# A change to a kernel

A Trainium2 kernel in raw Bass. Each change is traced through the code before it is run; then its result is given, and at the end why.

## The inputs

The reference program's inputs, by name, type and shape:

~~~text
x: float32 [32, 256, 384]
adj: float32 [32, 256, 256]
L0_gnn_Wl: float32 [2, 384, 384]
L0_gnn_bl: float32 [2, 384]
L0_gnn_Ws: float32 [2, 384, 384]
L0_gnn_bs: float32 [2, 384]
L0_gnn_Wr: float32 [2, 384, 384]
L0_gnn_br: float32 [2, 384]
L0_gnn_ln_w: float32 [2, 384]
L0_gnn_ln_b: float32 [2, 384]
L1_gnn_Wq: float32 [384, 384]
L1_gnn_bq: float32 [384]
L1_gnn_Wk: float32 [384, 384]
L1_gnn_bk: float32 [384]
L1_gnn_Wv: float32 [384, 384]
L1_gnn_bv: float32 [384]
L1_gnn_beta: float32 []
~~~

## The kernel

This version passes the check below.

~~~python
from contextlib import ExitStack
import numpy as np
import concourse.bass as bass
from concourse import mybir
F32 = mybir.dt.float32
F32R = mybir.dt.float32r
BF16 = mybir.dt.bfloat16
F16 = mybir.dt.float16
ALU = mybir.AluOpType
ACT = mybir.ActivationFunctionType
AX = mybir.AxisListType
P = 128
NH = 12
VP = 3
SLOTS = 3
EPS_GRAPH = 1e-12
EPS_NORM = 1e-5
EPS_ATTN = 1e-10
MASKED = -9000000000000000.0
BIG = 3.0e38
PARTS = ((0, 0), (0, 1), (1, 0))
HEADS = (0, 4, 8, 9, 1, 5, 2, 6, 10, 11, 3, 7)
ORDER = {
    "pe": """
        turn_y.0-1 attend.5-1 weights.7-1 turn_y.1-1 scores.9-1 a_mix.0-1 attend.6-1 scores.10-1 attend.7-1
        turn_y.2-1 weights.8-1 a_mix.1-1 q.0 weights.9-1 scores.11-1 q.1 q.2 attend.8-1 k.0 weights.10-1 k.1
        turn_h.0 attend.9-1 k.2 weights.11-1 turn_h.1 attend.10-1 v.0 turn_h.2 v.1 attend.11-1 b_scores.0
        b_proj.0 turn_x.0 b_proj.1 turn_x.1 b_proj.2 b_proj.3 b_turn.0 turn_x.2 scores.0 b_proj.4 scores.1
        b_proj.5 weights.0 scores.2 a_scores.0 scores.3 weights.1 b_mix.0 scores.4 attend.0 attend.1 weights.2
        b_mix.1 a_proj.0 scores.5 weights.3 attend.2 a_turn.0 a_proj.1 a_proj.2 attend.3 weights.4 scores.6
        a_proj.3 scores.7 weights.5 a_proj.4 weights.6 attend.4 a_proj.5 scores.8""",
    "act": """
        turn_y.0-1 scores.8-1 weights.7-1 turn_y.1-1 scores.9-1 turn_y.2-1 weights.8-1 scores.10-1 q.0
        weights.9-1 q.1 h_norm.0 q.2 scores.11-1 k.0 weights.10-1 turn_h.0 k.1 k.2 turn_h.1 weights.11-1
        turn_h.2 v.0 v.1 b_proj.0 turn_x.0 b_scores.0 b_proj.1 turn_x.1 b_proj.2 c_norm.0 turn_x.2 b_proj.3
        b_turn.0 scores.0 c_store.0 scores.1 b_proj.4 b_proj.5 weights.0 scores.2 weights.1 scores.3 weights.2
        scores.4 a_scores.0 b_norm.0 a_proj.0 a_turn.0 weights.3 b_apply.0 a_proj.1 scores.5 weights.4
        scores.6 a_proj.2 a_proj.3 weights.5 a_proj.4 b_norm2.0 weights.6 scores.7 a_proj.5""",
    "dve": """
        scores.8-1 turn_y.0-1 a_proj.5-1 attend.5-1 scores.9-1 weights.7-1 turn_y.1-1 a_mix.0-1 scores.10-1
        turn_y.2-1 attend.7-1 weights.8-1 a_mix.1-1 h_norm.0 q.0 scores.11-1 weights.9-1 q.1 q.2 h_apply.0 k.0
        weights.10-1 attend.9-1 turn_h.0 k.1 k.2 turn_h.1 weights.11-1 turn_h.2 attend.11-1 c_sum.0 v.0 v.1
        b_scores.0 c_stat.0 b_proj.0 turn_x.0 b_proj.1 c_stat.1 turn_x.1 b_mask.0 c_norm.0 scores.0 c_apply.0
        b_turn.0 scores.1 turn_x.2 scores.2 b_proj.4 weights.0 b_proj.5 a_scores.0 scores.3 weights.1 b_mix.0
        attend.1 scores.4 weights.2 b_mix.1 b_norm.0 a_mask.0 b_apply.0 a_proj.0 weights.3 a_turn.0 scores.5
        a_proj.1 attend.3 scores.6 weights.4 b_resid.0 b_resid.1 weights.5 b_norm2.0 scores.7 a_proj.4 b_out.0
        weights.6""",
    "pool": """
        q.0 c_sum.0 v.0 v.1 b_turn.0 q.2 b_apply.0 a_turn.0""",
}
SPLITS = {
    "act": """
        a_scores.0 a_scores.0 a_scores.0 a_scores.0 a_scores.0 a_scores.0 a_scores.0 a_scores.0 a_scores.0
        a_proj.1 a_proj.1 a_proj.2 a_proj.2 a_proj.3 a_proj.3 a_proj.4 a_proj.4 a_proj.5
        b_proj.0 b_proj.1 b_proj.2 b_proj.3 b_proj.4 b_proj.5 a_proj.1 a_proj.2 a_proj.3""",
    "dve": """
        a_mask.0 a_mask.0 a_mask.0 a_mask.0 a_mask.0 a_mask.0 a_mask.0 a_mask.0 a_mask.0
        a_proj.1 a_proj.1 a_proj.1 a_proj.1 a_proj.4 a_proj.4 a_proj.4 a_proj.4 a_proj.5
        b_turn.0 b_turn.0 b_proj.4 b_proj.5 b_proj.5 a_mask.0 a_proj.1 a_proj.4 a_proj.4""",
}
STAGE_D = ("c_sum", "c_stat", "c_norm", "c_apply", "c_store")
STAGE_C = ("q", "k", "v", "scores", "weights", "attend")
def schedule(engine, t, batches):
    steps = []
    for word in ORDER[engine].split():
        step, _, late = word.partition("-")
        name, k = step.split(".")
        if name in STAGE_D:
            stage = 3
        elif name in STAGE_C:
            stage = 2
        else:
            stage = 0 if name.startswith("a_") or name == "turn_x" else 1
        at = t - int(late or 0)
        if 0 <= at - stage < batches:
            steps.append((name, int(k), at))
    return steps
def graph_attention_kernel(nc, x, adj, wl, ws, wr, bl, bs, br, ln_w, ln_b,
                           wq, wk, wv, bq, bk, bv, beta, out):
    NB, S, D = x.shape
    NT = S // P
    NC = D // P
    HD = D // NH
    HPG = P // HD
    LAYERS = wl.shape[0]
    TEMPER = float(D) ** -0.5
    SCALE = float(HD) ** -0.5
    assert NT == 2 and NC == 3 and LAYERS == 2 and HD == 32
    x_v = x.rearrange("b (i p) d -> b p i d", p=P)
    adj_v = adj.rearrange("b (i p) j -> b p i j", p=P)
    out_v = out.rearrange("b (i p) d -> b p i d", p=P)
    with ExitStack() as ctx:
        def sb(name, shape, dt=F32):
            return ctx.enter_context(nc.sbuf_tensor(name, shape, dt))
        def bank(name):
            return ctx.enter_context(nc.psum_tensor(name, [P, 512], F32))
        def sem(name):
            return ctx.enter_context(nc.semaphore(name))
        w_graph = [[sb(f"w_graph{l}{p}", [P, NC, 3, D], F32R) for p in "hl"] for l in range(LAYERS)]
        w_qkv = [sb(f"w_qkv{p}", [P, NC, 3, D], F32R) for p in "hl"]
        bias_rows = sb("bias_rows", [P, 3, D], F32R)
        pick_bias = [sb(f"pick_bias{l}", [P, P], F32R) for l in range(LAYERS)]
        ident = sb("ident", [P, P])
        q_bias = sb("q_bias", [P, NC])
        k_bias = sb("k_bias", [P, NC])
        v_bias = sb("v_bias", [P, D])
        g1_col = sb("g1_col", [P, NC])
        b1_col = sb("b1_col", [P, NC])
        g2_row = sb("g2_row", [P, D])
        b2_row = sb("b2_row", [P, D])
        beta_col = sb("beta_col", [P, 1])
        x_in = sb("x_in", [P, NT, D])
        adj_in = sb("adj_in", [P, NT, S])
        hT_ac = [sb(f"hT_ac{p}", [P, NC, S], F32R) for p in "hl"]
        hT_b = [sb(f"hT_b{p}", [P, NC, S], F32R) for p in "hl"]
        expu = sb("expu", [P, NT, S])
        attT = [sb(f"attT{p}", [P, NT, S], F32R) for p in "hl"]
        up = [sb(f"up{p}", [P, NT, P], F32R) for p in "hl"]
        low = [sb(f"low{p}", [P, NT, P], F32R) for p in "hl"]
        hlr = [sb(f"hlr{p}", [P, NT, 2, D], F32R) for p in "hl"]
        self_part = sb("self_part", [P, NT, D])
        mixed = sb("mixed", [P, NT, D])
        normed = sb("normed", [P, NT, D])
        diag_tmp = sb("diag_tmp", [P, NT, P], BF16)
        y_in = sb("y_in", [P, NT, D])
        res = sb("res", [P, NT, D])
        bias_adj = sb("bias_adj", [P, NT, S])
        qk_hi = sb("qk_hi", [P, 2, NC, S], F32R)
        qk_lo = sb("qk_lo", [P, 2, NC, S], F32R)
        q_st = sb("q_st", [P, NH, S], F32R)
        k_st = sb("k_st", [P, NH, S], F32R)
        v_parts = sb("v_parts", [P, NT, NH, VP, HD], BF16)
        v_rest = sb("v_rest", [P, NT, D])
        neg_adj = v_rest[:, :, 0:S]
        masked = sb("masked", [P, NT, S])
        prob = sb("prob", [P, 2, NT, S])
        pT_hi = sb("pT_hi", [P, 2, NT, S], F16)
        pT_lo = sb("pT_lo", [P, 2, NT, S], F16)
        result = sb("result", [P, NT, D])
        att = result[:, :, :].rearrange("p i (h d) -> p i h d", h=NH)
        negmax = sb("negmax", [P, NT])
        ubias = sb("ubias", [P, NT])
        zsum = sb("zsum", [P, NT])
        ssum = sb("ssum", [P, NT])
        diag = sb("diag", [P, NT])
        inv_s = {k: sb(f"inv_s_{k}", [P, NT]) for k in "ab"}
        hmin = sb("hmin", [P, NT, NH])
        hsum = sb("hsum", [P, NT, NH])
        hinv = sb("hinv", [P, NT, NH])
        norms = ("a", "b", "y", "c")
        stats = {k: sb(f"stats_{k}", [P, NT, 6]) for k in norms}
        mv = {k: sb(f"mv_{k}", [P, NT, 2]) for k in norms}
        var = {k: sb(f"var_{k}", [P, NT]) for k in "ab"}
        var.update({k: mv[k][:, :, 1] for k in "yc"})
        eps = {"a": EPS_GRAPH, "b": EPS_GRAPH, "y": EPS_NORM, "c": EPS_NORM}
        shift = sb("shift", [P, NT])
        inv_s2 = {k: sb(f"inv_s2_{k}", [P, NT]) for k in "ab"}
        eps_col = {EPS_GRAPH: sb("eps_graph", [P, 1]), EPS_NORM: sb("eps_norm", [P, 1])}
        lnv = {k: sb(f"lnv_{k}", [P, NT]) for k in norms}
        y0 = {k: sb(f"y0_{k}", [P, NT]) for k in norms}
        tmp = {k: sb(f"tmp_{k}", [P, NT]) for k in norms}
        rstd = {k: sb(f"rstd_{k}", [P, NT]) for k in norms}
        def flat(ap):
            return ap.rearrange("p i j -> p (i j)")[:, 0:D]
        staging = [flat(prob[:, 0, :, :]), flat(prob[:, 1, :, :]), flat(bias_adj[:, :, :])]
        staging += [y_in[:, i, :] for i in range(NT)] + [flat(masked[:, :, :])]
        staging += [buf[:, i, :] for buf in (res, result, v_rest) for i in range(NT)]
        BATCH = 3 * NC
        bank_w = [bank("bank_w0"), bank("bank_w1")]
        bank_u = bank("bank_u")
        bank_t = bank("bank_t")
        bank_m = bank("bank_m")
        bank_s = bank("bank_s")
        bank_p = bank("bank_p")
        bank_o = bank("bank_o")
        s_setup = sem("s_setup")
        s_const = sem("s_const")
        s_stage = [sem(f"s_stage{n}") for n in range(3)]
        s_w_hi, s_split = sem("s_w_hi"), sem("s_split")
        s_pool_c = sem("s_pool_c")
        s_xa, s_xb = sem("s_xa"), sem("s_xb")
        s_adj = {k: sem(f"s_adj_{k}") for k in "abc"}
        s_tx_pe, s_tx_hi, s_tx_lo = sem("s_tx_pe"), sem("s_tx_hi"), sem("s_tx_lo")
        s_th_pe, s_th_f, s_th_lo = sem("s_th_pe"), sem("s_th_f"), sem("s_th_lo")
        s_ty_pe, s_ty_hi, s_ty_lo = sem("s_ty_pe"), sem("s_ty_hi"), sem("s_ty_lo")
        s_u, s_ub, s_exp, s_em = sem("s_u"), sem("s_ub"), sem("s_exp"), sem("s_em")
        s_proj, s_proj_hi, s_proj_rd = sem("s_proj"), sem("s_proj_hi"), sem("s_proj_rd")
        s_at, s_at_hi, s_at_lo, s_cut = sem("s_at"), sem("s_at_hi"), sem("s_at_lo"), sem("s_cut")
        s_mix, s_mix_rd = sem("s_mix"), sem("s_mix_rd")
        s_var = {k: sem(f"s_var_{k}") for k in norms}
        s_ln = {k: sem(f"s_ln_{k}") for k in norms}
        s_y0 = {k: sem(f"s_y0_{k}") for k in norms}
        s_self, s_diag = sem("s_self"), sem("s_diag")
        s_shift, s_scaled, s_affine, s_affine_mid = sem("s_shift"), sem("s_scaled"), sem("s_affine"), sem("s_affine_mid")
        s_hinv, s_csum, s_csum_mid = sem("s_hinv"), sem("s_csum"), sem("s_csum_mid")
        s_h1, s_resid, s_y = sem("s_h1"), sem("s_resid"), sem("s_y")
        s_res, s_badj = sem("s_res"), sem("s_badj")
        s_qk, s_qk_hi, s_qk_lo = sem("s_qk"), sem("s_qk_hi"), sem("s_qk_lo")
        s_stack = {k: [sem(f"s_stack_{k}{r}") for r in range(HPG)] for k in "qk"}
        s_v, s_v_hi, s_v_rd, s_v_all, s_v_mid = sem("s_v"), sem("s_v_hi"), sem("s_v_rd"), sem("s_v_all"), sem("s_v_mid")
        s_sc, s_msk, s_prob = sem("s_sc"), sem("s_msk"), sem("s_prob")
        s_pt, s_pt_hi, s_pt_lo = sem("s_pt"), sem("s_pt_hi"), sem("s_pt_lo")
        s_pv, s_att = sem("s_pv"), sem("s_att")
        s_out_ok, s_out = sem("s_out_ok"), sem("s_out")
        s_dve, s_pool = sem("s_dve"), sem("s_pool")
        def wait(eng, s, count):
            if count > 0:
                eng.wait_ge(s, count)
        STACKED = 16 * SLOTS
        def layer_a(t):
            return 2 * t
        def layer_b(t):
            return 2 * t - 1
        def run(steps, todo):
            for name, k, at in todo:
                if name in steps:
                    steps[name](at, k)
        def pipeline(eng, order, body):
            latest = max(int(word.partition("-")[2] or 0) for word in ORDER[order].split())
            anchors = SPLITS.get(order, "").split()
            for t in range(NB + 3 + latest):
                todo = []
                if order == "pool" and t < 3:
                    todo.append(("split", t, t))
                for name, k, at in schedule(order, t, NB):
                    if order == "pe" and (name, k, at) in (("b_proj", 0, 1), ("q", 0, 2)):
                        todo.append(("split", at, t))
                    todo.append((name, k, at))
                    if order == "dve" and (name, k, at) == ("turn_x", 2, 0):
                        todo.append(("constants", 0, t))
                    for piece, anchor in enumerate(anchors):
                        if anchor == f"{name}.{k}" and at == (0, 0, 1)[piece // BATCH]:
                            todo.append(("split", piece, t))
                body(t, todo)
        block = ctx.enter_context(nc.Block())
        @block.sync
        def _(sp):
            def stack(c, which):
                side = "qk".index(which)
                wait(sp, s_qk_lo, NC * (2 * c + side + 1))
                for r in range(HPG):
                    for slot in range(SLOTS):
                        part = (qk_hi, (qk_lo, qk_hi)[side], (qk_hi, qk_lo)[side])[slot]
                        sp.dma_start((q_st, k_st)[side][slot * HD:(slot + 1) * HD, r::HPG, :].bitcast(F32),
                                     part[r * HD:(r + 1) * HD, side, :, :].bitcast(F32)).then_inc(s_stack[which][r], 16)
            def body(t):
                in_a, in_b, in_c = t < NB, 1 <= t <= NB, 2 <= t <= NB + 1
                if in_c:
                    wait(sp, s_em, 2 * (layer_a(t - 1) + 1) if t <= NB
                         else 2 * (layer_b(t - 1) + 1))
                    sp.dma_start(adj_in[:, :, :], adj_v[t - 2]).then_inc(s_adj["c"], 16)
                if in_a:
                    wait(sp, s_resid, (t - 1) * NT)
                    if t == 1:
                        sp.wait_ge(s_tx_pe, NC)
                    sp.dma_start(x_in[:, :, :], x_v[t]).then_inc(s_xa, 16)
                if in_c:
                    stack(t - 2, "q")
                if in_b:
                    if in_c:
                        wait(sp, s_badj, t - 1)
                    else:
                        wait(sp, s_em, 2 * (layer_a(t - 1) + 1))
                    sp.dma_start(adj_in[:, :, :], adj_v[t - 1]).then_inc(s_adj["b"], 16)
                if t == 1:
                    load(2)
                if in_c:
                    stack(t - 2, "k")
                if in_b:
                    if in_a:
                        wait(sp, s_tx_pe, NC * (t + 1))
                    else:
                        wait(sp, s_resid, (t - 1) * NT)
                    sp.dma_start(x_in[:, :, :], x_v[t - 1]).then_inc(s_xb, 16)
                if in_a:
                    if in_b:
                        wait(sp, s_em, 2 * (layer_b(t) + 1))
                    sp.dma_start(adj_in[:, :, :], adj_v[t]).then_inc(s_adj["a"], 16)
            def load(n):
                mats = [w[n] for w in (wl, ws, wr)] if n < LAYERS else (wq, wk, wv)
                for k in range(BATCH):
                    q = BATCH * n + k
                    wait(sp, s_split, q - len(staging) + 1)
                    sp.dma_start(staging[q % len(staging)], mats[k // NC][k % NC * P:(k % NC + 1) * P, :]
                                 ).then_inc(s_stage[n], 16)
            def body_and_weights(t):
                body(t)
                if t == 0:
                    load(0)
                    load(1)
            for t in range(NB + 2):
                body_and_weights(t)
            sp.wait_ge(s_out, 16 * NB)
        @block.tensor
        def _(pe):
            def mm(dst, lhsT, rhs, start, stop):
                return nc.tensor.matmul(dst, lhsT, rhs, start=start, stop=stop)
            def turn_x(t, k):
                pe.wait_ge(s_xa, 16 * (t + 1))
                wait(pe, s_th_lo, NC * t) if k == 0 else None
                wait(pe, s_tx_lo, NC * t + k)
                for i in range(NT):
                    last = nc.tensor.transpose(bank_t[:, i * P:(i + 1) * P], x_in[:, i, k * P:(k + 1) * P], ident[:, :])
                last.then_inc(s_tx_pe, 1)
            def turn_h(t, k):
                pe.wait_ge(s_h1, NT * t)
                if k == 0:
                    wait(pe, s_ty_lo, NC * (t - 1))
                    pe.wait_ge(s_tx_lo, NC * t)
                wait(pe, s_th_lo, NC * (t - 1) + k)
                for i in range(NT):
                    last = nc.tensor.transpose(bank_t[:, i * P:(i + 1) * P], normed[:, i, k * P:(k + 1) * P], ident[:, :])
                last.then_inc(s_th_pe, 1)
            def turn_y(t, k):
                pe.wait_ge(s_y, NT * t)
                if k == 0:
                    pe.wait_ge(s_th_lo, NC * t)
                    if t != NB:
                        pe.wait_ge(s_tx_lo, NC * (t + 1))
                wait(pe, s_ty_lo, NC * (t - 1) + k)
                for i in range(NT):
                    last = nc.tensor.transpose(bank_t[:, i * P:(i + 1) * P], y_in[:, i, k * P:(k + 1) * P], ident[:, :])
                last.then_inc(s_ty_pe, 1)
            def graph_scores(n, hT, ready):
                ready()
                wait(pe, s_at_lo, n)
                for i in range(NT):
                    for c in range(NC):
                        for a, b in PARTS:
                            last = mm(bank_u[:, i * S:(i + 1) * S], hT[a][:, c, i * P:(i + 1) * P], hT[b][:, c, :],
                                      c == 0 and (a, b) == PARTS[0], c == NC - 1 and (a, b) == PARTS[-1])
                last.then_inc(s_u, 1)
            def a_scores(t, _k):
                graph_scores(layer_a(t), hT_ac, lambda: pe.wait_ge(s_tx_lo, NC * (t + 1)))
            def b_scores(t, _k):
                graph_scores(layer_b(t), hT_b, lambda: pe.wait_ge(s_th_lo, NC * t))
            def projection(n, layer, hT, j):
                m, i = j // 2, j % 2
                if j in (2, 3):
                    pe.wait_ge(s_proj_rd, 4 * n + j - 1)
                if j >= 4:
                    pe.wait_ge(s_self, 2 * n + j - 3)
                for c in range(NC):
                    for a, b in PARTS:
                        mm(bank_w[i][:, 0:D], hT[a][:, c, i * P:(i + 1) * P], w_graph[layer][b][:, c, m, :],
                           c == 0 and (a, b) == PARTS[0], False)
                mm(bank_w[i][:, 0:D], pick_bias[layer][:, :], bias_rows[:, m, :], False, True).then_inc(s_proj, 1)
            def a_proj(t, j):
                if j < 2:
                    wait(pe, s_proj_rd, 4 * layer_a(t) - 1 + j)
                if j == 0:
                    pe.wait_ge(s_tx_lo, NC * (t + 1))
                if t == 0 and j % 2 == 0:
                    pe.wait_ge(s_split, NC * (j // 2 + 1))
                projection(layer_a(t), 0, hT_ac, j)
            def b_proj(t, j):
                if j < 2:
                    wait(pe, s_proj_rd, 4 * layer_b(t) - 1 + j)
                    wait(pe, s_v_rd, NT * (t - 1) - 1 + j)
                if j == 0:
                    pe.wait_ge(s_th_lo, NC * t)
                projection(layer_b(t), 1, hT_b, j)
            def graph_turn(n):
                pe.wait_ge(s_em, 2 * (n + 1))
                for j in range(NT):
                    for i in range(NT):
                        last = nc.tensor.transpose(bank_u[:, j * S + i * P:j * S + (i + 1) * P],
                                                   expu[:, i, j * P:(j + 1) * P], ident[:, :])
                last.then_inc(s_at, 1)
            def mix(n, i):
                pe.wait_ge(s_cut, n + 1)
                pe.wait_ge(s_proj_rd, 4 * (n + 1))
                wait(pe, s_mix_rd, 2 * n + i)
                other = 1 - i
                terms = ((up, i, None, i, 0), (low, i, None, i, 1), (attT, other, i, other, i))
                count = 0
                for src, jb, ib, j, side in terms:
                    for a, b in PARTS:
                        w = src[a][:, jb, :] if ib is None else src[a][:, jb, ib * P:(ib + 1) * P]
                        last = mm(bank_m[:, 0:D], w, hlr[b][:, j, side, :], count == 0, count == 8)
                        count += 1
                last.then_inc(s_mix, 1)
            def qk(t, side, g):
                s, j = t - 2, NC * side + g
                if j == 0:
                    pe.wait_ge(s_ty_lo, NC * (t - 1))
                if j < 2:
                    last_layer = layer_b(t - 1) if t == NB + 1 else layer_a(t - 1)
                    pe.wait_ge(s_proj_rd, 4 * last_layer + 3 + j)
                else:
                    pe.wait_ge(s_qk_lo, 6 * s + j - 1)
                for c in range(NC):
                    for a, b in PARTS:
                        last = mm(bank_w[j % 2][:, 0:S], w_qkv[a][:, c, side, g * P:(g + 1) * P], hT_ac[b][:, c, :],
                                  c == 0 and (a, b) == PARTS[0], c == NC - 1 and (a, b) == PARTS[-1])
                last.then_inc(s_qk, 1)
            def v(t, i):
                s = t - 2
                pe.wait_ge(s_qk_lo, 6 * s + 5 + i)
                for c in range(NC):
                    for a, b in PARTS:
                        last = mm(bank_w[i][:, 0:D], hT_ac[a][:, c, i * P:(i + 1) * P], w_qkv[b][:, c, 2, :],
                                  c == 0 and (a, b) == PARTS[0], c == NC - 1 and (a, b) == PARTS[-1])
                last.then_inc(s_v, 1)
            def scores(t, k):
                s, h = t - 2, HEADS[k]
                if k == 0 or HEADS[k - 1] % HPG != h % HPG:
                    pe.wait_ge(s_stack["q"][h % HPG], STACKED * (s + 1))
                    pe.wait_ge(s_stack["k"][h % HPG], STACKED * (s + 1))
                wait(pe, s_msk, NT * (NH * s + k))
                for i in range(NT):
                    last = mm(bank_s[:, i * S:(i + 1) * S], q_st[0:SLOTS * HD, h, i * P:(i + 1) * P],
                              k_st[0:SLOTS * HD, h, :], True, True)
                last.then_inc(s_sc, 1)
            def weights(t, h):
                s = t - 2
                pe.wait_ge(s_prob, NT * (NH * s + h + 1))
                wait(pe, s_pt_lo, NH * s + h)
                for j in range(NT):
                    for i in range(NT):
                        last = nc.tensor.transpose(bank_p[:, j * S + i * P:j * S + (i + 1) * P],
                                                   prob[:, h % 2, i, j * P:(j + 1) * P], ident[:, :])
                last.then_inc(s_pt, 1)
            def attend(t, k):
                s, h, b = t - 2, HEADS[k], k % 2
                pe.wait_ge(s_pt_lo, NH * s + k + 1)
                if k == 0:
                    pe.wait_ge(s_v_all, NT * (s + 1))
                if b == 0:
                    wait(pe, s_att, NH // 2 * s + k // 2)
                for i in range(NT):
                    at = (2 * i + b) * VP * HD
                    for j in range(NT):
                        vp = v_parts[:, j, h, :, :].rearrange("p a d -> p (a d)")
                        mm(bank_o[:, at:at + VP * HD], pT_hi[:, b, j, i * P:(i + 1) * P], vp, j == 0, False)
                        last = mm(bank_o[:, at:at + 2 * HD], pT_lo[:, b, j, i * P:(i + 1) * P], vp[:, 0:2 * HD],
                                  False, j == NT - 1)
                last.then_inc(s_pv, 1)
            steps = {
                "split": lambda t, n: pe.wait_ge(s_setup, n + 1),
                "turn_x": turn_x, "turn_h": turn_h, "turn_y": turn_y,
                "a_scores": a_scores, "b_scores": b_scores, "a_proj": a_proj, "b_proj": b_proj,
                "a_turn": lambda t, k: graph_turn(layer_a(t)), "b_turn": lambda t, k: graph_turn(layer_b(t)),
                "a_mix": lambda t, k: mix(layer_a(t), k), "b_mix": lambda t, k: mix(layer_b(t), k),
                "q": lambda t, k: qk(t, 0, k), "k": lambda t, k: qk(t, 1, k), "v": v, "scores": scores, "weights": weights, "attend": attend,
            }
            pe.wait_ge(s_pool_c, 3)
            pipeline(pe, "pe", lambda t, todo: run(steps, todo))
        @block.scalar
        def _(act):
            nc.scalar.preload_act_table_set("natural_log_exp_and_others")
            for m, b in enumerate((bl, bs, br)):
                for half in range(2):
                    act.dma_start((self_part, self_part, mixed)[m][32 * half:32 * half + LAYERS, m % 2, :], b
                                  ).then_inc(s_const, 16)
            for col, v in ((q_bias, bq), (k_bias, bk), (g1_col, ln_w[0, :]), (b1_col, ln_b[0, :])):
                act.dma_start(col[:, :], v.rearrange("(g p) -> p g", p=P), allow_slow_non_contiguous=True
                              ).then_inc(s_const, 16)
            for row, v in ((v_bias, bv), (g2_row, ln_w[1, :]), (b2_row, ln_b[1, :]), (beta_col, beta)):
                act.dma_start(row[:, :], v.partition_broadcast(P)).then_inc(s_const, 16)
            def split(_t, piece):
                n, k = piece // BATCH, piece % BATCH
                if k == 0:
                    act.wait_ge(s_stage[n], 16 * BATCH)
                w = (w_graph[0], w_graph[1], w_qkv)[n]
                nc.scalar.activation(w[0][:, k % NC, k // NC, :], staging[piece % len(staging)], ACT.Copy).then_inc(s_w_hi, 1)
            def turn_x(t, k):
                act.wait_ge(s_tx_pe, NC * t + k + 1)
                if k == 0:
                    wait(act, s_v, NT * (t - 1))
                nc.scalar.activation(hT_ac[0][:, k, :], bank_t[:, 0:S], ACT.Copy).then_inc(s_tx_hi, 1)
            def turn_y(t, k):
                act.wait_ge(s_ty_pe, NC * (t - 1) + k + 1)
                if k == 0 and t != NB:
                    act.wait_ge(s_proj, 6 * layer_a(t) + 6)
                nc.scalar.activation(hT_ac[0][:, k, :], bank_t[:, 0:S], ACT.Copy).then_inc(s_ty_hi, 1)
            def turn_h(t, k):
                act.wait_ge(s_th_pe, NC * (t - 1) + k + 1)
                f = mixed[:, 0, 0:S] if k == 0 else (mixed[:, 1, 0:S] if k == 1 else self_part[:, 0, 0:S])
                for dst in (f, hT_b[0][:, k, :]):
                    nc.scalar.activation(dst, bank_t[:, 0:S], ACT.Relu, bias=b1_col[:, k:k + 1],
                                         scale=g1_col[:, k:k + 1]).then_inc(s_th_f, 1)
            def graph_exp(n):
                act.wait_ge(s_ub, n + 1)
                wait(act, s_at, n)
                for i in range(NT):
                    nc.scalar.activation(expu[:, i, :], bank_u[:, i * S:(i + 1) * S], ACT.Exp, bias=ubias[:, i:i + 1],
                                         scale=TEMPER, accum_out=zsum[:, i:i + 1]).then_inc(s_exp, 1)
            def proj_hi(n, j):
                m, i = j // 2, j % 2
                act.wait_ge(s_proj, 6 * n + j + 1)
                if m == 1:
                    act.wait_ge(s_diag, NT * (n + 1))
                    wait(act, s_mix_rd, 2 * n)
                    nc.scalar.activation(self_part[:, i, :], bank_w[i][:, 0:D], ACT.Copy,
                                         scale=diag[:, i:i + 1]).then_inc(s_self, 1)
                else:
                    if j == 0:
                        wait(act, s_mix, 2 * n)
                    nc.scalar.activation(hlr[0][:, i, m // 2, :], bank_w[i][:, 0:D], ACT.Copy).then_inc(s_proj_hi, 1)
            def graph_turn(n):
                act.wait_ge(s_at, n + 1)
                wait(act, s_mix, 2 * n)
                wait(act, s_cut, n)
                nc.scalar.activation(attT[0][:, :, :].rearrange("p j i -> p (j i)"), bank_u[:, :], ACT.Copy).then_inc(s_at_hi, 1)
            def root(k, index):
                act.wait_ge(s_var[k], (index + 1) * (NT if k in "yc" else 1))
                nc.scalar.activation(lnv[k][:, :], var[k] if k in "yc" else var[k][:, :], ACT.Ln,
                                     bias=eps_col[eps[k]][:, :]).then_inc(s_ln[k], 1)
                act.wait_ge(s_ln[k], index + 1)
                nc.scalar.activation(y0[k][:, :], lnv[k][:, :], ACT.Exp, scale=-0.5).then_inc(s_y0[k], 1)
            def b_apply(t, _k):
                act.wait_ge(s_shift, t)
                for i in range(NT):
                    nc.scalar.activation(normed[:, i, :], mixed[:, i, :], ACT.Identity, bias=shift[:, i:i + 1],
                                         scale=rstd["b"][:, i:i + 1]).then_inc(s_scaled, 1)
            def c_norm(t, _k):
                root("c", t - 3)
            def c_store(t, _k):
                act.wait_ge(s_out_ok, (t - 2) * NT)
                act.dma_start(out_v[t - 3], result[:, :, :]).then_inc(s_out, 16)
            def qk(t, side, g):
                s, j = t - 2, NC * side + g
                act.wait_ge(s_qk, 6 * s + j + 1)
                if g == 0:
                    for r in range(HPG):
                        wait(act, s_stack["qk"[side]][r], STACKED * s)
                nc.scalar.activation(qk_hi[:, side, g, :], bank_w[j % 2][:, 0:S], ACT.Identity,
                                     bias=(q_bias, k_bias)[side][:, g:g + 1]).then_inc(s_qk_hi, 1)
            def v(t, i):
                s = t - 2
                act.wait_ge(s_v, NT * s + i + 1)
                if i == 0:
                    wait(act, s_pv, NH * s)
                nc.scalar.activation(v_parts[:, i, :, 0, :], bank_w[i][:, 0:D].rearrange("p (h d) -> p h d", h=NH),
                                     ACT.Copy).then_inc(s_v_hi, 1)
            def scores(t, h):
                s = t - 2
                wait(act, s_pt, NH * s + max(h - 1, 0))
                for i in range(NT):
                    act.wait_ge(s_msk, NT * (NH * s + h) + i + 1)
                    nc.scalar.activation(prob[:, h % 2, i, :], masked[:, i, :], ACT.Exp, bias=hmin[:, i, h:h + 1],
                                         scale=-1.0, accum_out=hsum[:, i, HEADS[h]:HEADS[h] + 1]).then_inc(s_prob, 1)
            def weights(t, h):
                s = t - 2
                act.wait_ge(s_pt, NH * s + h + 1)
                wait(act, s_pv, NH * s + max(h - 1, 0))
                nc.scalar.activation(pT_hi[:, h % 2, :, :].rearrange("p j i -> p (j i)"), bank_p[:, :], ACT.Copy).then_inc(s_pt_hi, 1)
            steps = {
                "split": split, "turn_x": turn_x, "turn_h": turn_h, "turn_y": turn_y,
                "a_scores": lambda t, k: graph_exp(layer_a(t)), "b_scores": lambda t, k: graph_exp(layer_b(t)),
                "a_proj": lambda t, k: proj_hi(layer_a(t), k), "b_proj": lambda t, k: proj_hi(layer_b(t), k),
                "a_turn": lambda t, k: graph_turn(layer_a(t)), "b_turn": lambda t, k: graph_turn(layer_b(t)),
                "h_norm": lambda t, k: root("a", t - 1), "b_norm": lambda t, k: root("b", t - 1),
                "b_norm2": lambda t, k: root("y", t - 1), "b_apply": b_apply, "c_norm": c_norm, "c_store": c_store,
                "q": lambda t, k: qk(t, 0, k), "k": lambda t, k: qk(t, 1, k), "v": v, "scores": scores, "weights": weights,
            }
            pipeline(act, "act", lambda t, todo: run(steps, todo))
        @block.vector
        def _(dve):
            ve = nc.vector
            links = [0]
            def mark(ins):
                ins.then_inc(s_dve, 1)
                links[0] += 1
            def settle():
                dve.wait_ge(s_dve, links[0])
            def link(ins):
                mark(ins)
                settle()
            def constants(_t, _k):
                dve.wait_ge(s_pool_c, 3)
                for e, col in eps_col.items():
                    link(ve.memset(col[:, :], e))
                for l in range(LAYERS):
                    link(ve.tensor_tensor(pick_bias[l][:, :], ident[:, l:l + 1].to_broadcast([P, P]),
                                          ident[:, 32 + l:33 + l].to_broadcast([P, P]), ALU.add))
                dve.wait_ge(s_const, 16 * 14)
                for m, src in ((slice(0, 2), self_part[:, 0:2, :]), (slice(2, 3), mixed[:, 0:1, :])):
                    link(ve.tensor_copy(bias_rows[0:LAYERS, m, :], src[0:LAYERS]))
                    link(ve.tensor_copy(bias_rows[32:32 + LAYERS, m, :], src[32:32 + LAYERS]))
                    link(ve.tensor_tensor(bias_rows[32:32 + LAYERS, m, :], src[32:32 + LAYERS],
                                          bias_rows[32:32 + LAYERS, m, :], ALU.subtract))
                link(ve.tensor_scalar(beta_col[:, :], beta_col[:, :], 1.0 / SCALE, None, ALU.mult))
            def split(_t, piece):
                n, k = piece // BATCH, piece % BATCH
                w = (w_graph[0], w_graph[1], w_qkv)[n]
                dve.wait_ge(s_w_hi, piece + 1)
                ve.tensor_tensor(w[1][:, k % NC, k // NC, :], staging[piece % len(staging)],
                                 w[0][:, k % NC, k // NC, :], ALU.subtract).then_inc(s_split, 1)
                if k == BATCH - 1:
                    dve.wait_ge(s_split, piece + 1)
                    dve.sem_inc(s_setup, 1)
            def turn_x(t, k):
                dve.wait_ge(s_tx_hi, NC * t + k + 1)
                ve.tensor_tensor(hT_ac[1][:, k, :], bank_t[:, 0:S], hT_ac[0][:, k, :], ALU.subtract).then_inc(s_tx_lo, 1)
            def turn_y(t, k):
                dve.wait_ge(s_ty_hi, NC * (t - 1) + k + 1)
                ve.tensor_tensor(hT_ac[1][:, k, :], bank_t[:, 0:S], hT_ac[0][:, k, :], ALU.subtract).then_inc(s_ty_lo, 1)
            def turn_h(t, k):
                dve.wait_ge(s_th_f, 2 * (NC * (t - 1) + k + 1))
                f = mixed[:, 0, 0:S] if k == 0 else (mixed[:, 1, 0:S] if k == 1 else self_part[:, 0, 0:S])
                ve.tensor_tensor(hT_b[1][:, k, :], f, hT_b[0][:, k, :], ALU.subtract).then_inc(s_th_lo, 1)
            def graph_scores(n):
                dve.wait_ge(s_u, n + 1)
                link(ve.tensor_reduce(negmax[:, :], bank_u[:, :].rearrange("p (i j) -> p i j", i=NT), AX.X, ALU.max, negate=True))
                ve.tensor_scalar(ubias[:, :], negmax[:, :], TEMPER, None, ALU.mult).then_inc(s_ub, 1)
            def graph_mask(n, k, count):
                wait(dve, s_self, 2 * n)
                dve.wait_ge(s_adj[k], count)
                for i in range(NT):
                    dve.wait_ge(s_exp, 2 * n + i + 1)
                    ve.scalar_tensor_tensor(expu[:, i, :], expu[:, i, :], 1.0, adj_in[:, i, :], ALU.mult, ALU.mult,
                                            accum_out=ssum[:, i:i + 1]).then_inc(s_em, 1)
                dve.wait_ge(s_em, 2 * (n + 1))
                mark(ve.scalar_tensor_tensor(inv_s[k][:, :], zsum[:, :], EPS_ATTN, ssum[:, :], ALU.mult, ALU.add))
                for i in range(NT):
                    ve.scalar_tensor_tensor(diag_tmp[:, i, :], expu[:, i, i * P:(i + 1) * P], 1.0, ident[:, :],
                                            ALU.mult, ALU.mult, accum_out=diag[:, i:i + 1]).then_inc(s_diag, 1)
                settle()
                link(ve.reciprocal(inv_s[k][:, :], inv_s[k][:, :]))
                mark(ve.tensor_tensor(inv_s2[k][:, :], inv_s[k][:, :], inv_s[k][:, :], ALU.mult))
            def projection(n, j):
                m, i = j // 2, j % 2
                if m != 1:
                    dve.wait_ge(s_proj_hi, 4 * n + (j if m == 0 else j - 2) + 1)
                    ve.tensor_tensor(hlr[1][:, i, m // 2, :], bank_w[i][:, 0:D], hlr[0][:, i, m // 2, :],
                                     ALU.subtract).then_inc(s_proj_rd, 1)
            def graph_turn(n):
                dve.wait_ge(s_at_hi, n + 1)
                ve.tensor_tensor(attT[1][:, :, :].rearrange("p j i -> p (j i)"), bank_u[:, :],
                                 attT[0][:, :, :].rearrange("p j i -> p (j i)"), ALU.subtract).then_inc(s_at_lo, 1)
            def mix(n, i, k):
                dve.wait_ge(s_mix, 2 * n + i + 1)
                dve.wait_ge(s_self, 2 * (n + 1))
                ve.tensor_tensor(mixed[:, i, :], bank_m[:, 0:D], self_part[:, i, :], ALU.add).then_inc(s_mix_rd, 1)
                dve.wait_ge(s_mix_rd, 2 * n + i + 1)
                mark(ve.bn_stats(stats[k][:, i, :], mixed[:, i, :]))
            def refine(k, index, factor=None):
                v = var[k] if k in "yc" else var[k][:, :]
                y, t1, t2 = y0[k][:, :], tmp[k][:, :], rstd[k][:, :]
                dve.wait_ge(s_y0[k], index + 1)
                mark(ve.scalar_tensor_tensor(t1, v, eps[k], y, ALU.add, ALU.mult))
                if factor is not None:
                    mark(ve.tensor_tensor(t2, y, factor, ALU.mult))
                settle()
                link(ve.scalar_tensor_tensor(t1, t1, -0.5, y, ALU.mult, ALU.mult))
                link(ve.scalar_tensor_tensor(t2, t1, 1.5, y if factor is None else t2, ALU.add, ALU.mult))
            def graph_norm(k):
                settle()
                for i in range(NT):
                    mark(ve.bn_aggr(mv[k][:, i, :], stats[k][:, i, :]))
                settle()
                ve.tensor_tensor(var[k][:, :], mv[k][:, :, 1], inv_s2[k][:, :], ALU.mult).then_inc(s_var[k], 1)
            def h_apply(t, _k):
                refine("a", t - 1, inv_s["a"][:, :])
                for i in range(NT):
                    ve.tensor_scalar(normed[:, i, :], mixed[:, i, :], mv["a"][:, i, 0:1], rstd["a"][:, i:i + 1],
                                     ALU.subtract, ALU.mult).then_inc(s_h1, 1)
            def b_apply(t, _k):
                refine("b", t - 1, inv_s["b"][:, :])
                ve.scalar_tensor_tensor(shift[:, :], mv["b"][:, :, 0], -1.0, rstd["b"][:, :], ALU.mult, ALU.mult
                                        ).then_inc(s_shift, 1)
            def b_resid(t, i):
                if i == 0:
                    dve.wait_ge(s_xb, 16 * t)
                dve.wait_ge(s_affine, NT * (t - 1) + i + 1)
                ve.scalar_tensor_tensor(normed[:, i, :], normed[:, i, :], 0.0, x_in[:, i, :],
                                        ALU.max, ALU.add).then_inc(s_resid, 1)
                dve.wait_ge(s_resid, NT * (t - 1) + i + 1)
                mark(ve.bn_stats(stats["y"][:, i, :], normed[:, i, :]))
            def b_norm2(t, _k):
                settle()
                for i in range(NT):
                    ve.bn_aggr(mv["y"][:, i, :], stats["y"][:, i, :]).then_inc(s_var["y"], 1)
            def b_out(t, _k):
                refine("y", t - 1)
                if t != 1:
                    dve.wait_ge(s_res, t - 1)
                for i in range(NT):
                    ve.tensor_scalar(y_in[:, i, :], normed[:, i, :], mv["y"][:, i, 0:1], rstd["y"][:, i:i + 1],
                                     ALU.subtract, ALU.mult).then_inc(s_y, 1)
            def qk(t, side, g):
                s, j = t - 2, NC * side + g
                dve.wait_ge(s_qk_hi, 6 * s + j + 1)
                ve.scalar_tensor_tensor(qk_lo[:, side, g, :], bank_w[j % 2][:, 0:S],
                                        (q_bias, k_bias)[side][:, g:g + 1], qk_hi[:, side, g, :],
                                        ALU.add, ALU.subtract).then_inc(s_qk_lo, 1)
            def v(t, i):
                s = t - 2
                dve.wait_ge(s_v_hi, NT * s + i + 1)
                if i == 0:
                    dve.wait_ge(s_badj, s + 1)
                ve.tensor_tensor(v_rest[:, i, :].rearrange("p (h d) -> p h d", h=NH),
                                 bank_w[i][:, 0:D].rearrange("p (h d) -> p h d", h=NH),
                                 v_parts[:, i, :, 0, :], ALU.subtract).then_inc(s_v_rd, 1)
            def scores(t, h):
                s = t - 2
                dve.wait_ge(s_sc, NH * s + h + 1)
                if h == 0:
                    dve.wait_ge(s_badj, s + 1)
                wait(dve, s_prob, NT * (NH * s + h))
                for i in range(NT):
                    ve.tensor_tensor_reduce(masked[:, i, :], bank_s[:, i * S:(i + 1) * S], bias_adj[:, i, :],
                                            -SCALE, BIG, ALU.add, ALU.min, hmin[:, i, h:h + 1]).then_inc(s_msk, 1)
            def weights(t, h):
                s = t - 2
                dve.wait_ge(s_pt_hi, NH * s + h + 1)
                ve.tensor_tensor(pT_lo[:, h % 2, :, :].rearrange("p j i -> p (j i)"), bank_p[:, :],
                                 pT_hi[:, h % 2, :, :].rearrange("p j i -> p (j i)"), ALU.subtract).then_inc(s_pt_lo, 1)
            def attend(t, k):
                if k % 2 == 1:
                    s, a, b = t - 2, HEADS[k - 1], HEADS[k]
                    if k == 1:
                        wait(dve, s_out, 16 * s)
                    dve.wait_ge(s_pv, NH * s + k + 1)
                    ve.tensor_reduce(att[:, :, a:b + 1:b - a, :],
                                     bank_o[:, 0:NT * 2 * VP * HD].rearrange("p (i h a d) -> p i h d a", i=NT, h=2, a=VP),
                                     AX.X, ALU.add).then_inc(s_att, 1)
            def c_sum(t, _k):
                s = t - 3
                dve.wait_ge(s_prob, NT * NH * (s + 1))
                ve.reciprocal(hinv[:, :, :], hsum[:, :, :]).then_inc(s_hinv, 1)
            def c_stat(t, i):
                dve.wait_ge(s_csum, NT * (t - 3) + i + 1)
                mark(ve.bn_stats(stats["c"][:, i, :], result[:, i, :]))
            def c_norm(t, _k):
                settle()
                for i in range(NT):
                    ve.bn_aggr(mv["c"][:, i, :], stats["c"][:, i, :]).then_inc(s_var["c"], 1)
            def c_apply(t, _k):
                refine("c", t - 3)
                for i in range(NT):
                    ve.tensor_scalar(result[:, i, :], result[:, i, :], mv["c"][:, i, 0:1], rstd["c"][:, i:i + 1],
                                     ALU.subtract, ALU.mult).then_inc(s_out_ok, 1)
            def a_mask(t, _k):
                graph_mask(layer_a(t), "a", 16 * (t + 1))
            def b_mask(t, _k):
                graph_mask(layer_b(t), "b", 16 * t)
            steps = {
                "split": split, "constants": constants, "turn_x": turn_x, "turn_h": turn_h, "turn_y": turn_y,
                "a_scores": lambda t, k: graph_scores(layer_a(t)), "b_scores": lambda t, k: graph_scores(layer_b(t)),
                "a_mask": a_mask, "b_mask": b_mask,
                "a_proj": lambda t, k: projection(layer_a(t), k), "b_proj": lambda t, k: projection(layer_b(t), k),
                "a_turn": lambda t, k: graph_turn(layer_a(t)), "b_turn": lambda t, k: graph_turn(layer_b(t)),
                "a_mix": lambda t, k: mix(layer_a(t), k, "a"), "b_mix": lambda t, k: mix(layer_b(t), k, "b"),
                "h_norm": lambda t, k: graph_norm("a"), "b_norm": lambda t, k: graph_norm("b"),
                "h_apply": h_apply, "b_apply": b_apply, "b_resid": b_resid,
                "b_norm2": b_norm2, "b_out": b_out, "c_sum": c_sum, "c_stat": c_stat, "c_norm": c_norm, "c_apply": c_apply,
                "q": lambda t, k: qk(t, 0, k), "k": lambda t, k: qk(t, 1, k), "v": v, "scores": scores, "weights": weights, "attend": attend,
            }
            pipeline(dve, "dve", lambda t, todo: run(steps, todo))
        @block.gpsimd
        def _(pool):
            gp = nc.gpsimd
            gp.memset(bias_rows[:, :, :].bitcast(F32), 0.0).then_inc(s_pool_c, 1)
            gp.memset(ident[:, :], 1.0).then_inc(s_pool_c, 1)
            pool.wait_ge(s_pool_c, 2)
            gp.affine_select(out=ident[:, :], in_=ident[:, :], pattern=[[-1, P]], compare_op=ALU.is_equal, fill=0.0,
                             base=0, channel_multiplier=1).then_inc(s_pool_c, 1)
            pool.wait_ge(s_pool_c, 3)
            pool.wait_ge(s_setup, 1)
            def graph_turn(n):
                pool.wait_ge(s_at_lo, n + 1)
                wait(pool, s_mix, 2 * n)
                for part in range(2):
                    blocks = attT[part][:, :, :].rearrange("p j (i q) -> p (j i) q", i=NT)[:, 0::3, :]
                    for dst, sign in ((up, 1), (low, -1)):
                        ins = gp.affine_select(out=dst[part][:, :, :], in_=blocks, pattern=[[0, NT], [-sign, P]],
                                               compare_op=ALU.is_gt, fill=0.0, base=0, channel_multiplier=sign)
                ins.then_inc(s_cut, 1)
            def q(t, g):
                s = t - 2
                if g == 0:
                    pool.wait_ge(s_adj["c"], 16 * (s + 1))
                    wait(pool, s_msk, NT * NH * s)
                    wait(pool, s_v_all, NT * s)
                    gp.tensor_scalar(neg_adj[:, :, :], adj_in[:, :, :], 0.0, MASKED / SCALE, ALU.is_le, ALU.mult
                                     ).then_inc(s_pool, 1)
                    gp.tensor_scalar(bias_adj[:, :, :], adj_in[:, :, :], 0.0, beta_col[:, 0:1], ALU.max, ALU.mult
                                     ).then_inc(s_pool, 1)
                    pool.wait_ge(s_pool, 2 * (s + 1))
                    gp.tensor_tensor(bias_adj[:, :, :], bias_adj[:, :, :], neg_adj[:, :, :], ALU.add).then_inc(s_badj, 1)
                if g == 2:
                    pool.wait_ge(s_y, NT * (s + 1))
                    wait(pool, s_csum, NT * s)
                    gp.tensor_tensor(res[:, :, :], y_in[:, :, :], v_bias[:, :].unsqueeze(1).to_broadcast([P, NT, D]),
                                     ALU.add).then_inc(s_res, 1)
            def b_apply(t, _k):
                s = t - 1
                for i in range(NT):
                    pool.wait_ge(s_scaled, NT * s + i + 1)
                    gp.tensor_tensor(normed[:, i, :], normed[:, i, :], g2_row[:, :], ALU.mult).then_inc(s_affine_mid, 1)
                for i in range(NT):
                    pool.wait_ge(s_affine_mid, NT * s + i + 1)
                    gp.tensor_tensor(normed[:, i, :], normed[:, i, :], b2_row[:, :], ALU.add).then_inc(s_affine, 1)
            def c_sum(t, _k):
                s = t - 3
                pool.wait_ge(s_hinv, s + 1)
                pool.wait_ge(s_att, NH // 2 * (s + 1))
                for i in range(NT):
                    gp.tensor_tensor(att[:, i, :, :], att[:, i, :, :],
                                     hinv[:, i, :].unsqueeze(2).to_broadcast([P, NH, HD]), ALU.mult).then_inc(s_csum_mid, 1)
                for i in range(NT):
                    pool.wait_ge(s_csum_mid, NT * s + i + 1)
                    gp.tensor_tensor(result[:, i, :], result[:, i, :], res[:, i, :], ALU.add).then_inc(s_csum, 1)
            def v(t, i):
                s = t - 2
                pool.wait_ge(s_v_rd, NT * s + i + 1)
                wait(pool, s_pv, NH * s)
                rest = v_rest[:, i, :].rearrange("p (h d) -> p h d", h=NH)
                gp.tensor_copy(v_parts[:, i, :, 1, :], rest).then_inc(s_v_mid, 1)
                pool.wait_ge(s_v_mid, NT * s + i + 1)
                gp.tensor_tensor(v_parts[:, i, :, 2, :], rest, v_parts[:, i, :, 1, :], ALU.subtract).then_inc(s_v_all, 1)
            steps = {
                "a_turn": lambda t, k: graph_turn(layer_a(t)), "b_turn": lambda t, k: graph_turn(layer_b(t)),
                "q": q, "v": v, "b_apply": b_apply, "c_sum": c_sum,
                "split": lambda t, n: pool.wait_ge(s_setup, n + 1),
            }
            pipeline(pool, "pool", lambda t, todo: run(steps, todo))
_WEIGHTS_T = ("L0_gnn_Wl", "L0_gnn_Ws", "L0_gnn_Wr")
_INS = ["x", "adj", "L0_gnn_Wl", "L0_gnn_Ws", "L0_gnn_Wr", "L0_gnn_bl", "L0_gnn_bs", "L0_gnn_br",
        "L0_gnn_ln_w", "L0_gnn_ln_b", "L1_gnn_Wq", "L1_gnn_Wk", "L1_gnn_Wv", "L1_gnn_bq", "L1_gnn_bk",
        "L1_gnn_bv", "L1_gnn_beta"]
def kernel(**inputs):
    import concourse.bacc as _bacc
    from concourse.bass_utils import run_bass_kernel_spmd as _run
    nc = _bacc.Bacc("TRN2", target_bir_lowering=False, num_devices=1)
    arrays, args = {}, []
    for name in _INS:
        a = np.asarray(inputs[name])
        if name in _WEIGHTS_T:
            a = a.transpose(0, 2, 1)
        if a.ndim == 0:
            a = a.reshape(1)
        a = np.ascontiguousarray(a)
        arrays[f"in_{name}"] = a
        args.append(nc.dram_tensor(f"in_{name}", a.shape, mybir.dt.from_np(a.dtype), kind="ExternalInput").ap())
    shape = arrays["in_x"].shape
    args.append(nc.dram_tensor("out_0", shape, F32, kind="ExternalOutput").ap())
    graph_attention_kernel(nc, *args)
    r = _run(nc, [arrays], core_ids=[0])
    return r.results[0]["out_0"]
~~~

## The check

Each version is built for the chip and then run in the instruction-level simulator with its race detector on. The run must end, and the outputs must be finite and agree with the reference within bounds. A version can fail by a data race, a semaphore race, a deadlock, NaN or inf, wrong values, a read of memory that it has not written, or a refusal by the build. The simulator fills memory that was never written with NaN and refuses most reads of bytes that still belong to an earlier tile.

## Change 1, to the kernel above

~~~diff
--- before.py
+++ after.py
@@ -476,15 +476,13 @@
                 nc.scalar.activation(hT_ac[0][:, k, :], bank_t[:, 0:S], ACT.Copy).then_inc(s_ty_hi, 1)
             def turn_h(t, k):
                 act.wait_ge(s_th_pe, NC * (t - 1) + k + 1)
-                f = mixed[:, 0, 0:S] if k == 0 else (mixed[:, 1, 0:S] if k == 1 else self_part[:, 0, 0:S])
-                for dst in (f, hT_b[0][:, k, :]):
+                for dst in (hT_b[0][:, k, :], bank_t[:, 0:S]):
                     nc.scalar.activation(dst, bank_t[:, 0:S], ACT.Relu, bias=b1_col[:, k:k + 1],
                                          scale=g1_col[:, k:k + 1]).then_inc(s_th_f, 1)
             def graph_exp(n):
                 act.wait_ge(s_ub, n + 1)
-                wait(act, s_at, n)
-                for i in range(NT):
-                    nc.scalar.activation(expu[:, i, :], bank_u[:, i * S:(i + 1) * S], ACT.Exp, bias=ubias[:, i:i + 1],
+                for i in range(NT):
+                    nc.scalar.activation(bank_u[:, i * S:(i + 1) * S], bank_u[:, i * S:(i + 1) * S], ACT.Exp, bias=ubias[:, i:i + 1],
                                          scale=TEMPER, accum_out=zsum[:, i:i + 1]).then_inc(s_exp, 1)
             def proj_hi(n, j):
                 m, i = j // 2, j % 2
@@ -599,18 +597,18 @@
                 ve.tensor_tensor(hT_ac[1][:, k, :], bank_t[:, 0:S], hT_ac[0][:, k, :], ALU.subtract).then_inc(s_ty_lo, 1)
             def turn_h(t, k):
                 dve.wait_ge(s_th_f, 2 * (NC * (t - 1) + k + 1))
-                f = mixed[:, 0, 0:S] if k == 0 else (mixed[:, 1, 0:S] if k == 1 else self_part[:, 0, 0:S])
-                ve.tensor_tensor(hT_b[1][:, k, :], f, hT_b[0][:, k, :], ALU.subtract).then_inc(s_th_lo, 1)
+                ve.tensor_tensor(hT_b[1][:, k, :], bank_t[:, 0:S], hT_b[0][:, k, :], ALU.subtract).then_inc(s_th_lo, 1)
             def graph_scores(n):
                 dve.wait_ge(s_u, n + 1)
                 link(ve.tensor_reduce(negmax[:, :], bank_u[:, :].rearrange("p (i j) -> p i j", i=NT), AX.X, ALU.max, negate=True))
                 ve.tensor_scalar(ubias[:, :], negmax[:, :], TEMPER, None, ALU.mult).then_inc(s_ub, 1)
             def graph_mask(n, k, count):
                 wait(dve, s_self, 2 * n)
+                wait(dve, s_at, n)
                 dve.wait_ge(s_adj[k], count)
                 for i in range(NT):
                     dve.wait_ge(s_exp, 2 * n + i + 1)
-                    ve.scalar_tensor_tensor(expu[:, i, :], expu[:, i, :], 1.0, adj_in[:, i, :], ALU.mult, ALU.mult,
+                    ve.scalar_tensor_tensor(expu[:, i, :], bank_u[:, i * S:(i + 1) * S], 1.0, adj_in[:, i, :], ALU.mult, ALU.mult,
                                             accum_out=ssum[:, i:i + 1]).then_inc(s_em, 1)
                 dve.wait_ge(s_em, 2 * (n + 1))
                 mark(ve.scalar_tensor_tensor(inv_s[k][:, :], zsum[:, :], EPS_ATTN, ssum[:, :], ALU.mult, ALU.add))
~~~

### Trace

1. Hunks in order.
- ScalarE `turn_h`: the scratch `f` in `mixed`/`self_part` goes. Two Relu activations now read `bank_t[:, 0:S]`; the first writes `hT_b[0][:, k, :]`, the second writes `bank_t[:, 0:S]` in place. Each increments `s_th_f`.
- ScalarE `graph_exp`: `wait(act, s_at, n)` goes. Exp writes `bank_u[:, i*S:(i+1)*S]` in place instead of `expu`.
- VectorE `turn_h`: reads `bank_t` instead of `f`.
- VectorE `graph_mask`: gains `wait(dve, s_at, n)`. Its multiply reads `bank_u` instead of `expu` and still writes `expu`.

2. Sizes. NT = 2 gives S = 256. `bank_u` is [128, 512] fp32: 2048 bytes per partition, one bank. Half i=0 is columns 0-255 and half i=1 is columns 256-511 of that bank, on all 128 partitions. `bank_t[:, 0:S]` is half of another bank. No allocation is added.

3. Legality. ScalarE writes fp32 to PSUM, a 4-byte dtype, which the Trainium skill's "PSUM — Partial Sum Buffer" lists as allowed. It also limits a VectorE instruction to one PSUM tensor input. `turn_h` has `bank_t` plus SBUF `hT_b[0]`; `graph_mask` has `bank_u` plus SBUF `adj_in`. Both meet the limit.

4. Who uses `bank_t` around `turn_h`? At t=1, k=0, TensorE transposes and raises `s_th_pe` to 1. ScalarE waits for 1 and raises `s_th_f` to 2. VectorE waits `2 * (NC * (t - 1) + k + 1)` = 2, so it reads after both activations. The k=1 transpose waits `s_th_lo >= 1`, now the increment of the last reader. At t=2, k=2 the waits are `s_th_pe` 6, `s_th_f` 12, and the transpose needed `s_th_lo` 5. `turn_x` at k=0 waits `s_th_lo >= NC * t`, and `turn_y` waits the same. Across engines the bank is handed on in turn.

5. Values in `turn_h`. The first activation reads the raw transpose; the second stores the fp32 relu; VectorE forms relu minus the high part, as before. Can the second activation's write overtake the first one's read? No wait stands between them. They share ScalarE's FIFO queue, and the Trainium skill does not say whether this same-engine write-after-read needs a semaphore. It stays a possible fault.

6. The moved `s_at` wait. The first writer of `expu` for layer n is now VectorE. The previous reader is TensorE `graph_turn(n-1)`, whose last transpose raises `s_at` to n. `wait(dve, s_at, n)` covers it: n=0 skips, n=1 waits 1, the last layer 2·NB−1 waits that count. Does ScalarE still need it? Exp waits `s_ub >= n+1`, which follows `s_u >= n+1`, which follows `wait(pe, s_at_lo, n)`. All users of `bank_u` from layer n−1 are done by then.

7. Exp against the max reduction. `link(ve.tensor_reduce(negmax...))` settles before the `ubias` instruction that increments `s_ub`, so VectorE's read of `bank_u` ends before ScalarE writes it.

8. TensorE overwriting `bank_u` in `graph_turn(n)`. It waits `s_em >= 2 * (n + 1)`, raised by the two mask instructions, now the last readers of the scores. That line closes it. The next layer's first matmul into each half has `start` set, so what `bank_u` then holds is overwritten.

9. Exp against the mask inside one layer. Layer 0: ScalarE issues Exp on columns 0-255 (`s_exp` to 1), then at once Exp on columns 256-511 (`s_exp` to 2), reading and writing `bank_u`. VectorE runs `dve.wait_ge(s_exp, 2 * n + i + 1)`; for i=0 that is 1. It then reads `bank_u[:, 0:256]`. Does another wait hold it until `s_exp` is 2? `s_self` and `s_at` are skipped at n=0. `s_adj["a"] >= 16` is a DMA count. VectorE steps between `a_scores.0` and `a_mask.0` belong to stages 1 and 2, absent at t=0; the splits anchored on `a_mask.0` come after it. Nothing holds it.

10. So VectorE's read of the first half is unordered with ScalarE's read and write of the second half. The bytes differ, but bank and quadrants are the same. The Trainium skill's "PSUM — Partial Sum Buffer" states that two engines on one bank × quadrant collide even on disjoint columns, and that guards must go by bank. Before the change this VectorE instruction touched only SBUF. At t=0 VectorE is already waiting when `s_exp` reaches 1, so the overlap is natural. Layer 1 repeats it: `b_mask` waits `s_exp >= 3` while the Exp raising 4 runs. For i=1 the wait of 2n+2 covers both.

11. Weighing. The hand-offs in steps 4, 6, 7 and 8 close on quoted waits, and semaphore counts are unchanged, so no deadlock is expected. The `bank_u` conflict of steps 9-10 lacks ordering on any schedule and arises at t=0, layer 0, before `turn_h` first runs at t=1. The same-engine question of step 5 ranks second. The forecast is a data race in the form of a PSUM bank conflict between ScalarE's second Exp and VectorE's first mask multiply.

Verdict before the run: it fails with a data race (chance of passing: 17 in 100).

### Result

The version failed with a data race.

~~~text
PsumBankConflict: PSUM bank conflict (core 0): DVE READ(bank_u) and the earlier Activation WRITE(bank_u) both use PSUM bank 2, partitions 0-31, and nothing orders them: the earlier instruction is Activation instruction #19 and engine DVE is only synchronized with Activation instructions through #18.
Prior Instruction I-20047 : ACT Activation out=[dt.float32@bank_u_set+256:[[512, 128], [1, 256]], dt.float32@zsum_set+1:[[2, 128], [1, 1]]] in=[dt.float32@bank_u_set+256:[[512, 128], [1, 256]], dt.float32@ubias_set+1:[[2, 128], [1, 1]], 0.05103103630798288, 0] func=ActivationFunctionType.Exp  update:S[s_exp]++1
Current Instruction I-26902 : DVE TensorScalarPtr wait:S[s_exp]>=1 out=[dt.float32@expu_set:[[512, 128], [1, 256]], dt.float32@ssum_set:[[2, 128], [1, 1]]] in=[dt.float32@bank_u_set:[[512, 128], [1, 256]], 1, dt.float32@adj_in_set:[[512, 128], [1, 256]]] op0=AluOpType.mult reverse0=False op1=AluOpType.mult reverse1=False apply_transpose=False is_tensor_scalar_addr=False is_scalar_tensor_tensor=True is_tensor_tensor_scan=False negate_second_output=False  update:S[s_em]++1
~~~

## Trying a fix

Steps 9 and 10 found this fault: Activation #19 is the Exp on `bank_u+256`, and the DVE instruction is the first mask multiply, whose `s_exp>=1` reaches only #18. Both use bank 2, so the first multiply must wait for both Exps.

~~~diff
--- before.py
+++ after.py
@@ -608,5 +608,5 @@
                 dve.wait_ge(s_adj[k], count)
                 for i in range(NT):
-                    dve.wait_ge(s_exp, 2 * n + i + 1)
+                    dve.wait_ge(s_exp, 2 * (n + 1))
                     ve.scalar_tensor_tensor(expu[:, i, :], bank_u[:, i * S:(i + 1) * S], 1.0, adj_in[:, i, :], ALU.mult, ALU.mult,
                                             accum_out=ssum[:, i:i + 1]).then_inc(s_em, 1)
~~~

Each layer adds two to `s_exp`, so `2 * (n + 1)` holds both multiplies until ScalarE has left `bank_u`. Neither Exp waits for `s_em`, so no cycle arises, and the next layer's Exps come after this wait through `s_ub`. In `turn_h`, VectorE already waits for both activations. The remaining risk is the same-engine write after read of `bank_t` there, which in-order ScalarE probably keeps safe. Passing is likely. Chance of passing: 88 in 100.

The patched version passed the check.

The run confirms that the repeated wait for both Exps ends the bank conflict, and that no second fault shows in the simulator; the patched version was not run on a chip. The patch cures the fault. It gives up the overlap of the first mask multiply with the second Exp and keeps every other part of the change.

## Why change 1 failed

The deciding rule is from the Trainium skill's "PSUM — Partial Sum Buffer": guards go by bank × quadrant, not by address. The per-half wait sufficed before the change because that multiply read `expu` in SBUF. By that page an overlap on a chip means a `PSUM_COLLISION` error and mostly wrong data for the colliding read, though a write colliding only with a read landed intact (not run on a chip).

The trace in hindsight. Steps 9 and 10 decided it for layer 0. The repeat at layer 1 in step 10 is false: VectorE runs `b_proj.1` before `b_mask.0`, and its wait for `s_proj_hi` 6 is met by a ScalarE instruction that the `act` order places after both Exps of `b_scores.0`. The Exp raising 4 is therefore done before the mask reads, although the wait on `s_exp` itself is 3. So "on any schedule" in step 11 holds for layer 0, but not for layer 1. The doubt of step 5, the in-place second Relu on `bank_t` with no wait after the first, stands unchanged in the patched version; the simulator does not object to it, which settles nothing about the chip.

To carry over. When a change moves a buffer from SBUF into a PSUM bank, recheck every wait that releases one column slice at a time: every access of another engine to that bank and quadrant must be ordered with each of the producer's accesses, not only with the one to its own slice. Either the consumer waits for the producer's last access, as in the patch, or the producer's next access waits for the consumer; a wait that stands elsewhere on the path, as at layer 1, counts too.
